# A change to a kernel

A Trainium2 kernel in raw Bass. Each change is traced through the code before it is run; then its result is given, and at the end why.

## The inputs

From the reference program:

~~~python
kernel_name = 'mk_metaformer_d1_conv_nchw512_r2_175e06'
~~~

The reference program's inputs, by name, type and shape:

~~~text
x: float32 [2, 256, 32, 32]
L0_conv_q_w1: float32 [128, 256]
L0_conv_q_g1: float32 [128]
L0_conv_q_b1: float32 [128]
L0_conv_q_w2: float32 [128, 128]
L0_conv_q_g2: float32 [128]
L0_conv_q_b2: float32 [128]
L0_conv_k_w1: float32 [128, 512]
L0_conv_k_g1: float32 [128]
L0_conv_k_b1: float32 [128]
L0_conv_k_w2: float32 [128, 128]
L0_conv_k_g2: float32 [128]
L0_conv_k_b2: float32 [128]
L0_conv_v_w: float32 [128, 512]
L0_conv_v_g: float32 [128]
L0_conv_v_b: float32 [128]
L0_conv_o_w: float32 [256, 128]
L0_conv_o_g: float32 [256]
L0_conv_o_b: float32 [256]
L0_ffn_Wg: float32 [256, 8]
L0_ffn_W1: float32 [8, 256, 1024]
L0_ffn_b1: float32 [8, 1024]
L0_ffn_W2: float32 [8, 1024, 256]
L0_ffn_b2: float32 [8, 256]
~~~

## The kernel

This version passes the check below. Parts that the changes do not touch are left out, as marked.

~~~python
from contextlib import ExitStack
import concourse.bass as bass
from concourse import mybir
F32 = mybir.dt.float32
F32R = mybir.dt.float32r
I32 = mybir.dt.int32
U32 = mybir.dt.uint32
ALU = mybir.AluOpType
ACT = mybir.ActivationFunctionType
AX = mybir.AxisListType
P = 128
B, C, N = 2, 256, 1024
TC = 128
KC = C // P
TOK = B * N
NBLK = TOK // P
UNIT = 512
UNITS = TOK // UNIT
BLKU = UNIT // P
E, H = 8, 1024
HJ = H // P
MBLK = TOK // P
LEAST = 2
BLOCKS = 2 * TOK // P + LEAST * E
# ... lines 25 to 31 stand in the diff
WCOLS = KC * H + HJ * C
PIECE = WCOLS // HJ
SCALE = float(TC) ** -0.5
CHAN_EPS, TOK_EPS, GATE_EPS = 1e-6, 1e-5, 1e-6
def metaformer_kernel(nc, x_cn_d, x_tok_d, q1_d, q2_d, k1_d, k2_d, v_d, o_d, aff_d, og_d, ob_d,
                      wg_d, w1_d, b1_d, w2_d, b2_d, out_d):
    ctx = ExitStack()
    with ctx:
        def sb(name, shape, dt=F32, stack=ctx):
            return stack.enter_context(nc.sbuf_tensor(name, shape, dt))
        def sem(name):
            return ctx.enter_context(nc.semaphore(name))
        xs_d = nc.dram_tensor("xn_rows", (TOK, ROW), F32, kind="Internal").ap()
        ident = sb("ident", [P, P])
        avg = sb("avg", [P, P])
        ones = sb("ones", [P, P])
# ... lines 48 to 54 stand in the diff
        eps_c = sb("eps_c", [P, 1])
        aff = sb("aff", [P, 10])
        w_g = sb("w_g", [P, KC, E])
        b1t = sb("b1t", [P, E * HJ])
# ... lines 59 to 61 left out
        with ExitStack() as s:
            xt2 = sb("xt2", [P, NBLK, KC, P], stack=s)
        s_raw = ctx.enter_context(ExitStack())
        w_raw = [w_raw0, sb("w_raw1", [P, WCOLS], stack=s_raw)]
# ... lines 66 to 86 left out
        w_hi = [sb(f"w_hi{i}", [P, WCOLS], F32R, s_w) for i in range(2)]
# ... lines 88 to 93 left out
            hot_r = sb("hot_r", [P, 2, HALF, P], F32R, s)
            hot_q = sb("hot_q", [P, 2, HALF, P], F32R, s)
# ... lines 96 to 107 left out
            ctx_hi = sb("ctx_hi", [P, UNIT], F32R, s_y)
            ctx_lo = sb("ctx_lo", [P, UNIT], F32R, s_y)
            o_tmp = sb("o_tmp", [P, 2, C], stack=s_y)
# ... lines 111 to 126 left out
        rinv = sb("rinv", [P, NBLK])
        bst = sb("bst", [P, NBLK, 6])
        mv = sb("mv", [P, NBLK, 2])
        rv = sb("rv", [P, NBLK])
        rhv = sb("rhv", [P, NBLK])
# ... lines 132 to 137 stand in the diff
        g1 = sb("g1", [P, HALF])
        top8 = sb("top8", [P, HALF, E])
# ... lines 140 to 143 left out
        scored = sb("scored", [P, 2, HALF, E])
        sel = sb("sel", [P, E, HALF])
# ... lines 146 to 158 stand in the diff
        posi = sb("posi", [P, 2, HALF], I32)
        qi = sb("qi", [P, 2, HALF], I32)
# ... lines 161 to 169 stand in the diff
        idx_in = sb("idx_in", [P, WIDE], U32)
        idx_out = sb("idx_out", [P, WIDE], U32)
        banks = ctx.enter_context(nc.psum_tensor("banks", [P, 8, 512], F32))
        x_loaded = [sem(f"x_loaded{u}") for u in range(UNITS)]
        conv_loaded = sem("conv_loaded")
        xtok_loaded = sem("xtok_loaded")
        bias_loaded = sem("bias_loaded")
# ... lines 177 to 182 stand in the diff
        centred = sem("centred")
        sq_ready = sem("sq_ready")
# ... lines 185 to 202 left out
        exp_done = sem("exp_done")
        t_ready = sem("t_ready")
        pt_hi_done = sem("pt_hi_done")
        pt_split = sem("pt_split")
        pv_ready = sem("pv_ready")
        ctx_hi_done = sem("ctx_hi_done")
        ctx_split = sem("ctx_split")
        o_ready = sem("o_ready")
        o_taken = sem("o_taken")
        x1_ready = sem("x1_ready")
        nmr_ready = sem("nmr_ready")
        xn2_ready = sem("xn2_ready")
        xt_ready = sem("xt_ready")
        xt_copied = sem("xt_copied")
        lg_ready = sem("lg_ready")
        shifted = sem("shifted")
        expd = sem("expd")
        scores_ready = sem("scores_ready")
# ... lines 221 to 229 stand in the diff
        x1_stored = sem("x1_stored")
        x_gathered = sem("x_gathered")
# ... lines 232 to 249 left out
        whi_done = sem("whi_done")
# ... lines 251 to 253 left out
        for b in range(B):
            u, w = 2 * b, 2 * b + 1
            PROJ += [("q1", u), ("q1", w), ("q2", u), ("q2", w), ("k1", u), ("v", u), ("k1", w),
# ... lines 257 to 268 stand in the diff
            odd = eng.value_load(starts[0:1, 2, e:e + 1], min_val=0, max_val=1)
            more = eng.value_load(starts[0:1, 3, e:e + 1], min_val=0, max_val=1)
            return t0, t1, odd, more
        def load_expert(sp, e):
# ... lines 273 to 278 left out
        def _(sp):
# ... lines 280 to 294 left out
            def store_rows(half):
                sp.wait_ge(xn2_ready, HALF * (half + 1))
                sp.wait_ge(scores_ready, half + 1)
                sp.dma_start(xs_d[half * HALF * P:(half + 1) * HALF * P, :].rearrange("(i p) c -> p i c", p=P),
                             xn2[:, half * HALF:(half + 1) * HALF, :]).then_inc(xs_stored, 16)
            store_rows(0)
# ... lines 301 to 307 stand in the diff
                load_expert(sp, e)
        @block.gpsimd
        def _(pool):
            pool.memset(ident[:, :], 0.0).then_inc(pool_step, 1)
            pool.memset(below[:, :], -1.0).then_inc(pool_step, 1)
            pool.memset(avg[:, :], 1.0 / C).then_inc(consts_made, 1)
            pool.memset(ones[:, :], 1.0).then_inc(consts_made, 1)
            pool.memset(eps_c[:, :], CHAN_EPS).then_inc(consts_made, 1)
            pool.wait_ge(pool_step, 2)
            pool.affine_select(out=ident[:, :], in_=ident[:, :], compare_op=ALU.not_equal, fill=1.0, base=0,
                               pattern=[[-1, P]], channel_multiplier=1).then_inc(consts_made, 1)
            pool.affine_select(out=below[:, :], in_=below[:, :], compare_op=ALU.is_ge, fill=0.0, base=0,
                               pattern=[[-1, P]], channel_multiplier=1).then_inc(consts_made, 1)
# ... lines 321 to 348 stand in the diff
                pool.wait_ge(idx_in_set, n + 1)
                pool.sem_inc(gathers_begun, 1)
                for i in range(WIDE):
# ... lines 352 to 362 left out
            pool.wait_ge(slots_ready, 1)
            pool.wait_ge(xs_stored, 32)
            gather(0)
            keep_scores(0)
# ... lines 367 to 372 stand in the diff
                pool.wait_ge(scores_moved, t + 1)
# ... lines 374 to 405 left out
            t1 = pool.value_load(starts[0:1, 0, E:E + 1], min_val=1, max_val=TMAX)
            pool.wait_ge(y_added, t1 * 32 + odd1 * 16 + 16)
# ... lines 408 to 414 stand in the diff
                if u >= 2:
# ... lines 416 to 461 left out
            def exp_row(r):
# ... lines 463 to 465 left out
                act.activation(prob[r % 2][:, :].rearrange("p (h m) -> p h m", h=2),
                               banks[:, 2 * (r % 2):2 * (r % 2) + 2, :], ACT.Exp, bias=rneg[:, r:r + 1], scale=SCALE,
                               accum_out=rsum[:, r:r + 1]).then_inc(exp_done, 1)
            def pt_high(r, h):
                g, i = divmod(r, BLKU)
                act.wait_ge(t_ready, 2 * r + h + 1)
                if g >= 2:
                    act.wait_ge(pv_ready, g - 1)
                act.activation(pt_hi[g % 2][:, 4 * h:4 * h + 4, i * P:(i + 1) * P],
                               banks[:, 4 + h, :].rearrange("p (m n) -> p m n", m=4), ACT.Copy
                               ).then_inc(pt_hi_done, 1)
            act.wait_ge(k_split, UNITS)
            def ctx_high(g):
# ... lines 479 to 485 stand in the diff
                    act.activation(xn2[:, i, 0:C], x1[:, i, :], ACT.Identity, bias=nmr[:, i:i + 1],
                                   scale=rstd_i[:, i:i + 1].bitcast(F32)).then_inc(xn2_ready, 1)
            def xt_copy(i):
                act.wait_ge(xt_ready, i + 1)
                act.activation(xt2[:, 2 * i:2 * i + 2, :, :],
                               banks[:, XT_BANK[i], :].rearrange("p (i k n) -> p i k n", i=2, k=KC), ACT.Copy
                               ).then_inc(xt_copied, 1)
# ... lines 493 to 513 stand in the diff
                               ).then_inc(xhi_done, 1)
            def tile(t, e, width, split):
                w = width * P
                for j in range(HJ):
                    act.wait_ge(l1_ready, t * HJ + (j + 1))
                    act.wait_ge(h_split, t * HJ + (j + 1))
# ... lines 520 to 546 left out
        def _(dve):
            steps = [0]
            def then(ins):
# ... lines 550 to 557 stand in the diff
                dve.tensor_tensor(c, c, banks[:, u:u + 1, :].broadcast_to([P, KC, UNIT]), ALU.subtract
# ... lines 559 to 615 left out
            def pt_low(r, h):
# ... lines 617 to 619 left out
                dve.tensor_tensor(pt_lo[g % 2][:, 4 * h:4 * h + 4, i * P:(i + 1) * P],
                                  banks[:, 4 + h, :].rearrange("p (m n) -> p m n", m=4), c.bitcast(F32),
                                  ALU.subtract).then_inc(pt_split, 1)
            def out_rows(g, pair):
                if pair == 0:
                    dve.wait_ge(exp_done, BLKU * (g + 1))
                    then(dve.reciprocal(rinv[:, g * BLKU:(g + 1) * BLKU], rsum[:, g * BLKU:(g + 1) * BLKU]))
# ... lines 627 to 633 stand in the diff
                        steps[0] += 1
                    else:
                        ins.then_inc(o_taken, 1)
                dve.wait_ge(o_taken, 2 * g + pair + 1)
                dve.wait_ge(dve_step, steps[0])
                for i in range(2):
                    k = g * BLKU + 2 * pair + i
                    dve.scalar_tensor_tensor(x1[:, k, :], o_tmp[:, i, :], 0.0, x1[:, k, :], ALU.max, ALU.add
                                             ).then_inc(x1_ready, 1)
                for i in range(2):
                    k = g * BLKU + 2 * pair + i
                    dve.wait_ge(x1_ready, k + 1)
                    dve.bn_stats(bst[:, k, :], x1[:, k, :]).then_inc(dve_step, 1)
                steps[0] += 2
                dve.wait_ge(dve_step, steps[0])
                for i in range(2):
                    k = g * BLKU + 2 * pair + i
# ... lines 651 to 674 stand in the diff
                dve.wait_ge(expd, half + 1)
                then(dve.tensor_reduce(g1[:, :], gate[:, :, :], AX.X, ALU.add))
                then(dve.reciprocal(g1[:, :], g1[:, :]))
                then(dve.tensor_tensor(gate[:, :, :], gate[:, :, :], g1[:, :].unsqueeze(2).broadcast_to(spread),
                                       ALU.mult))
                for i in range(HALF):
                    dve.max(top8[:, i, :], gate[:, i, :]).then_inc(dve_step, 1)
                steps[0] += HALF
                dve.wait_ge(dve_step, steps[0])
                for i in range(HALF):
                    dve.max_index(idx8[:, i, :], top8[:, i, :], gate[:, i, :]).then_inc(dve_step, 1)
                steps[0] += HALF
                dve.wait_ge(dve_step, steps[0])
                then(dve.tensor_copy(idxf[:, :, :], idx8[:, :, 0:2].rearrange("p i k -> p k i")))
                then(dve.tensor_tensor(hot_e[:, :, :, :], iota_e[:, :].unsqueeze(1).unsqueeze(1).broadcast_to(spread2),
                                       idxf[:, :, :].unsqueeze(3).broadcast_to(spread2), ALU.is_equal))
                dve.tensor_tensor(sel[:, :, :].rearrange("p e i -> p i e"), hot_e[:, 0, :, :], hot_e[:, 1, :, :],
                                  ALU.add).then_inc(sel_ready, 1)
                then(dve.tensor_tensor(g1[:, :], top8[:, :, 0], top8[:, :, 1], ALU.add))
                then(dve.tensor_scalar(g1[:, :], g1[:, :], GATE_EPS, None, ALU.add))
                then(dve.reciprocal(g1[:, :], g1[:, :]))
                then(dve.tensor_tensor(topg[:, :, :], top8[:, :, 0:2].rearrange("p i k -> p k i"),
                                       g1[:, :].unsqueeze(1).broadcast_to([P, 2, HALF]), ALU.mult))
                then(dve.tensor_tensor(scored[:, :, :, :], hot_e[:, :, :, :],
                                       topg[:, :, :].unsqueeze(3).broadcast_to(spread2), ALU.mult))
                dve.tensor_tensor(xn2[:, half * HALF:(half + 1) * HALF, C:], scored[:, 0, :, :], scored[:, 1, :, :],
# ... lines 701 to 709 stand in the diff
                dve.tensor_copy(run[half + 1][:, :], incl[:, :, HALF - 1]).then_inc(dve_step, 1)
                steps[0] += 1
                dve.tensor_tensor(rank[:, :, :], incl[:, :, :], bank[:, 0:E * HALF].rearrange("p (e i) -> p e i", e=E),
                                  ALU.add).then_inc(rank_taken, 1)
                dve.wait_ge(rank_taken, half + 1)
                then(dve.tensor_tensor(pos3[:, :, :, :], hot_e[:, :, :, :],
                                       rank[:, :, :].rearrange("p e i -> p i e").unsqueeze(1).broadcast_to(spread2),
                                       ALU.mult))
                then(dve.tensor_reduce(posf[:, :, :], pos3[:, :, :, :], AX.X, ALU.add))
                then(dve.tensor_copy(posi[:, :, :], posf[:, :, :]))
# ... lines 720 to 800 stand in the diff
                                  ALU.subtract).then_inc(x_split, 1)
            def tile(t, e, width, split):
                w = width * P
                for j in range(HJ):
                    dve.wait_ge(gelu_done, t * HJ + (j + 1 + RING))
# ... lines 806 to 824 left out
            for e in range(E):
                t0, t1, odd, more = expert_range(dve, e)
# ... lines 827 to 834 left out
        def _(pe):
            def product3(out, a_hi, a_lo, b_hi, b_lo, start, stop):
# ... lines 837 to 843 stand in the diff
                    ins = pe.matmul(banks[:, u, :], avg[:, :], x_cn[:, k, u * UNIT:(u + 1) * UNIT],
                                    start=k == 0, stop=k == KC - 1)
                ins.then_inc(mean_ready, 1)
            for u in range(UNITS):
                pe.wait_ge(sq_ready, u + 1)
                for k in range(KC):
                    ins = pe.matmul(banks[:, 4 + u, :], avg[:, :], sq[u % 2][:, k, :], start=k == 0, stop=k == KC - 1)
# ... lines 851 to 901 left out
            def scores(r):
# ... lines 903 to 910 left out
                for h in range(2):
                    kc = slice(h * UNIT, (h + 1) * UNIT)
                    ins = product3(banks[:, 2 * (r % 2) + h, :], q_hi[:, qc], q_lo[:, qc], k_hi[:, kc], k_lo[:, kc],
                                   True, True)
                ins.then_inc(s_ready, 1)
            def turn(r):
                pe.wait_ge(exp_done, r + 1)
                for h in range(2):
                    if r:
                        pe.wait_ge(pt_split, 2 * (r - 1) + h + 1)
                    for m in range(4):
                        ins = pe.transpose(banks[:, 4 + h, m * P:(m + 1) * P],
# ... lines 923 to 1016 stand in the diff
                    for k in range(KC):
                        ins = pe.transpose(banks[:, 6 + k, i * P:(i + 1) * P], xg[:, i, k * P:(k + 1) * P],
                                           ident[:, :])
                ins.then_inc(xg_turned, 1)
            def layer1(t, e, j, width):
                pe.wait_ge(gelu_done, t * HJ + (j + 1))
                w = width * P
                for k in range(KC):
                    c = slice(k * H + j * P, k * H + (j + 1) * P)
                    ins = product3(banks[:, j % RING, 0:w], w_hi[e % 2][:, c], w_lo[e % 2][:, c], x_hi[:, k, 0:w],
# ... lines 1027 to 1043 left out
            def tile(t, e, width):
# ... lines 1045 to 1049 left out
                    layer1(t, e, j, width)
                turn_x(t + 1)
                for j in range(HJ - RING, HJ):
                    layer2(t, e, j, width)
            pe.sem_inc(l2_done, HJ)
            turn_x(0)
            pe.wait_ge(starts_ready, 1)
            for e in range(E):
                t0, t1, odd, more = expert_range(pe, e)
                pe.wait_ge(w_split, HJ * (e + 1))
                with pe.If(odd):
# ... lines 1061 to 1086 left out
    out = nc.dram_tensor("out_rows", (TOK + TILE, C), F32, kind="ExternalOutput").ap()
# ... lines 1088 to 1090 left out
~~~

## The check

Each version is built for the chip and then run in the instruction-level simulator with its race detector on. The run must end, and the outputs must be finite and agree with the reference within bounds. A version can fail by a data race, a semaphore race, a deadlock, NaN or inf, wrong values, a read of memory that it has not written, or a refusal by the build. The simulator fills memory that was never written with NaN and refuses most reads of bytes that still belong to an earlier tile.

## Change 1, to the kernel above

~~~diff
--- before.py
+++ after.py
@@ -25,7 +25,8 @@
 TMAX = BLOCKS // 2
 WIDE = 3
 TILE = WIDE * P
-TILES = TMAX + MBLK // 2
+TILES = TMAX + 3
+SLOTS = TILES * WIDE
 HALF = NBLK // 2
 ROW = C + E
 RING = 4
@@ -48,7 +49,14 @@
         iota_r = sb("iota_r", [P, P])
         below = sb("below", [P, P])
         iota_e = sb("iota_e", [P, E])
-        iota_blk = sb("iota_blk", [P, E, MBLK])
+        own = sb("own", [P, E])
+        q_i = sb("q_i", [P, 1], I32)
+        k_i = sb("k_i", [P, 2], I32)
+        k_f = sb("k_f", [P, 2])
+        k_one = sb("k_one", [P, 1])
+        k_col = sb("k_col", [P, 1])
+        k_move = sb("k_move", [P, 1])
+        seg2 = sb("seg2", [P, 2, E + 1])
         seg = sb("seg", [P, E, HALF])
         token_id = sb("token_id", [P, NBLK])
         spare_row = sb("spare_row", [P, TILES, WIDE])
@@ -132,6 +140,7 @@
         ri0 = sb("ri0", [P, NBLK], I32)
         rstd_i = sb("rstd_i", [P, NBLK], I32)
         rt = sb("rt", [P, NBLK])
+        nmean = sb("nmean", [P, NBLK])
         nmr = sb("nmr", [P, NBLK])
         lg = sb("lg", [P, HALF, E])
         gate = sb("gate", [P, HALF, E])
@@ -146,13 +155,16 @@
         incl = sb("incl", [P, E, HALF])
         rank = sb("rank", [P, E, HALF])
         run = [sb(f"run{i}", [P, E]) for i in range(3)]
-        count = sb("count", [P, E])
-        over = sb("over", [P, E, MBLK])
-        blocks = sb("blocks", [P, E])
-        blocks_i = sb("blocks_i", [P, E], I32)
-        parts_i = sb("parts_i", [P, 2, E], I32)
-        parts = sb("parts", [P, 2, E])
-        parts_b = sb("parts_b", [P, 2, E])
+        blocks_i = sb("blocks_i", [P, 2, E], I32)
+        parts_i = sb("parts_i", [P, 3, E], I32)
+        parts = sb("parts", [P, 3, E + 1])
+        before = sb("before", [P, 2, E + 1])
+        odd_m = sb("odd_m", [P, E])
+        scrap = sb("scrap", [P, 2, E])
+        col_a = sb("col_a", [P, 1])
+        col_z = sb("col_z", [P, 1])
+        col_q = sb("col_q", [P, 1])
+        place = sb("place", [P, SLOTS])
         starts = sb("starts", [1, 4, E + 1], I32)
         pos3 = sb("pos3", [P, 2, HALF, E])
         posf = sb("posf", [P, 2, HALF])
@@ -161,9 +173,7 @@
         ri = sb("ri", [P, 2, HALF], I32)
         qf = sb("qf", [P, 2, HALF])
         rf = sb("rf", [P, 2, HALF])
-        slot_local = sb("slot_local", [P, E * MBLK + 1])
-        slot_id = sb("slot_id", [P, TILES, WIDE])
-        row_f = sb("row_f", [P, TILES, WIDE])
+        slot_t = sb("slot_t", [P, P])
         empty = sb("empty", [P, TILES, WIDE])
         row_in = sb("row_in", [P, TILES, WIDE], U32)
         row_out = sb("row_out", [P, TILES, WIDE], U32)
@@ -177,6 +187,9 @@
         w_loaded = [sem(f"w_loaded{i}") for i in range(2)]
         consts_made = sem("consts_made")
         pool_step = sem("pool_step")
+        newton_step = sem("newton_step")
+        guess_ready = sem("guess_ready")
+        rq_ready = sem("rq_ready")
         dve_step = sem("dve_step")
         act_step = sem("act_step")
         mean_ready = sem("mean_ready")
@@ -221,9 +234,12 @@
         sel_ready = sem("sel_ready")
         rank_ready = sem("rank_ready")
         rank_taken = sem("rank_taken")
-        hot_ready = sem("hot_ready")
+        hot_r_ready = sem("hot_r_ready")
+        hot_q_ready = sem("hot_q_ready")
         inv_ready = sem("inv_ready")
         inv_taken = sem("inv_taken")
+        place_ready = sem("place_ready")
+        table_ready = sem("table_ready")
         starts_ready = sem("starts_ready")
         slots_ready = sem("slots_ready")
         xs_stored = sem("xs_stored")
@@ -257,12 +273,11 @@
                      ("v", w), ("k2", u), ("k2", w)]
         AT = {item: n for n, item in enumerate(PROJ)}
         GROUPS = NBLK // BLKU
-        XT_STEP = [4 * (i // 2) + 11 + i % 2 for i in range(NBLK // 2)]
-        XT_BANK = [7] * 6 + [0, 1]
-        STEPS = XT_STEP[-1] + 1
-        LG_STEP, LG_BANK = (17, STEPS), (7, 2)
-        RANK_STEP, RANK_BANK = (19, STEPS), (7, 3)
-        INV_STEP, INV_BANK = (21, STEPS), (7, 4)
+        XT_STEP = [11, 12, 15, 16]
+        CTX_BANK = [6, 6, 6, 0]
+        O_BANK = [7, 7, 7, 7, 7, 1, 2, 3]
+        XT_BANK = [7, 7, 7, 7, 5, 6, 0, 1]
+        LG_COL, RANK_COL, INV_BANK, TABLE_BANK = (0, 64), (128, 256), 7, 2
         def expert_range(eng, e):
             t0 = eng.value_load(starts[0:1, 0, e:e + 1], min_val=0, max_val=TMAX)
             t1 = eng.value_load(starts[0:1, 0, e + 1:e + 2], min_val=1, max_val=TMAX)
@@ -301,7 +316,7 @@
             sp.wait_ge(x1_ready, NBLK)
             sp.dma_start(out_d[0:TOK, :].rearrange("(i p) c -> p i c", p=P), x1[:, :, :]).then_inc(x1_stored, 16)
             store_rows(1)
-            sp.wait_ge(lg_ready, 2)
+            sp.wait_ge(lg_ready, NBLK // 2)
             load_expert(sp, 1)
             for e in range(2, E):
                 sp.wait_ge(w_split, HJ * (e - 1))
@@ -321,28 +336,62 @@
             io = dict(allow_small_or_imprecise_dtypes=True)
             pool.iota(iota_r[:, :], [[1, P]], base=0, channel_multiplier=0, **io).then_inc(consts_made, 1)
             pool.iota(iota_e[:, :], [[1, E]], base=0, channel_multiplier=0, **io).then_inc(consts_made, 1)
-            pool.iota(iota_blk[:, :, :], [[0, E], [P, MBLK]], base=0, channel_multiplier=0, **io
-                      ).then_inc(consts_made, 1)
-            pool.memset(slot_local[:, P:], 0.0).then_inc(consts_made, 1)
+            pool.iota(q_i[:, :], [[0, 1]], base=0, channel_multiplier=1).then_inc(consts_made, 1)
             pool.memset(seg[:, :, :], 1.0).then_inc(pool_step, 1)
-            pool.wait_ge(pool_step, 3)
+            pool.memset(seg2[:, :, :], 1.0).then_inc(pool_step, 1)
+            pool.memset(own[:, :], 1.0).then_inc(pool_step, 1)
+            pool.wait_ge(pool_step, 5)
             pool.memset(seg[:, :, 0:1], 0.0).then_inc(consts_made, 1)
+            pool.memset(seg2[:, :, 0:1], 0.0).then_inc(consts_made, 1)
+            pool.memset(parts[:, :, 0:1], 0.0).then_inc(consts_made, 1)
+            pool.memset(starts[:, :, :], 0).then_inc(consts_made, 1)
+            pool.affine_select(out=own[:, :], in_=own[:, :], compare_op=ALU.is_ge, fill=0.0, base=0,
+                               pattern=[[-MBLK, E]], channel_multiplier=1).then_inc(pool_step, 1)
+            pool.wait_ge(pool_step, 6)
+            pool.affine_select(out=own[:, :], in_=own[:, :], compare_op=ALU.is_ge, fill=0.0, base=MBLK - 1,
+                               pattern=[[MBLK, E]], channel_multiplier=-1).then_inc(consts_made, 1)
             pool.iota(run[0][:, :], [[TOK, E]], base=0, channel_multiplier=0, **io).then_inc(consts_made, 1)
-            pool.memset(slot_id[:, :, :], 0.0).then_inc(consts_made, 1)
             pool.iota(token_id[:, :], [[P, NBLK]], base=1, channel_multiplier=1, **io).then_inc(consts_made, 1)
             pool.iota(spare_row[:, :, :],
                       [[0, TILES], [P, WIDE]], base=TOK + 1, channel_multiplier=1, **io).then_inc(consts_made, 1)
             pool.wait_ge(xtok_loaded, 16)
             pool.dma_start(out_d[TOK:TOK + TILE, :].rearrange("(i p) c -> p i c", p=P),
                            x1[:, 0:WIDE, :]).then_inc(y_added, 16)
-            pool.wait_ge(pv_ready, GROUPS)
-            pool.wait_ge(w_loaded[0], 32)
-            for k in range(HJ):
+            steps = [0]
+            def then(ins):
+                steps[0] += 1
+                ins.then_inc(newton_step, 1)
+                pool.wait_ge(newton_step, steps[0])
+            def inverse_std(g):
+                c = slice(g * BLKU, (g + 1) * BLKU)
+                y = rstd_i[:, c].bitcast(F32)
+                pool.wait_ge(guess_ready, g + 1)
+                for _ in range(3):
+                    then(pool.tensor_tensor(rt[:, c], y, rhv[:, c], ALU.mult))
+                    then(pool.tensor_tensor(rt[:, c], rt[:, c], y, ALU.mult))
+                    then(pool.tensor_scalar(rt[:, c], rt[:, c], 1.5, None, ALU.add))
+                    then(pool.tensor_tensor(y, rt[:, c], y, ALU.mult))
+                pool.tensor_tensor(nmr[:, c], nmean[:, c], y, ALU.mult).then_inc(nmr_ready, 1)
+            def w_low(k):
                 c = slice(k * PIECE, (k + 1) * PIECE)
-                pool.tensor_copy(w_hi[0][:, c], w_raw[0][:, c]).then_inc(whi_done, 1)
                 pool.wait_ge(whi_done, k + 1)
                 pool.tensor_tensor(w_lo[0][:, c], w_raw[0][:, c], w_hi[0][:, c].bitcast(F32),
                                    ALU.subtract).then_inc(w_split, 1)
+            def row_hots(half):
+                pool.wait_ge(rq_ready, half + 1)
+                if half:
+                    pool.wait_ge(inv_ready, half)
+                for i in range(HALF):
+                    pool.tensor_scalar(hot_r[:, 0, i, :], iota_r[:, :], rf[:, 0, i:i + 1], None, ALU.is_equal
+                                       ).then_inc(hot_r_ready, 1)
+            for g in range(GROUPS):
+                inverse_std(g)
+            for k in range(HJ // 2):
+                w_low(k)
+            row_hots(0)
+            for k in range(HJ // 2, HJ):
+                w_low(k)
+            row_hots(1)
             def gather(n):
                 pool.tensor_copy(idx_in[:, :], row_in[:, bass.ds(n, 1), :].rearrange("p a w -> p (a w)")
                                  ).then_inc(idx_in_set, 1)
@@ -367,6 +416,7 @@
             move_scores(0)
             pool.wait_ge(xg_turned, 1)
             gather(1)
+            pool.wait_ge(slots_ready, 2)
             pool.wait_ge(x1_stored, 16)
             pool.wait_ge(starts_ready, 1)
             def tile(t, e, block, width):
@@ -408,7 +458,7 @@
             pool.wait_ge(x_gathered, (t1 + 2) * (16 * WIDE))
         @block.scalar
         def _(act):
-            act.wait_ge(consts_made, 14)
+            act.wait_ge(consts_made, 16)
             act.wait_ge(conv_loaded, 16 * 10)
             for u in range(UNITS):
                 act.wait_ge(centred, u + 1)
@@ -479,7 +529,7 @@
                 act.wait_ge(pv_ready, g + 1)
                 if g:
                     act.wait_ge(o_ready, 2 * g)
-                act.activation(ctx_hi[:, :], banks[:, 6, :], ACT.Copy).then_inc(ctx_hi_done, 1)
+                act.activation(ctx_hi[:, :], banks[:, CTX_BANK[g], :], ACT.Copy).then_inc(ctx_hi_done, 1)
             def token_norm(g):
                 act.wait_ge(nmr_ready, g + 1)
                 for i in range(g * BLKU, (g + 1) * BLKU):
@@ -493,21 +543,36 @@
             def gate_exp(half):
                 act.wait_ge(shifted, half + 1)
                 act.activation(gate[:, :, :], lg[:, :, :], ACT.Exp).then_inc(expd, 1)
-            for step in range(STEPS):
-                if 1 <= step <= NBLK:
+            def w_high(k):
+                act.wait_ge(pv_ready, GROUPS)
+                act.wait_ge(w_loaded[0], 32)
+                c = slice(k * PIECE, (k + 1) * PIECE)
+                act.activation(w_hi[0][:, c], w_raw[0][:, c], ACT.Copy).then_inc(whi_done, 1)
+            for step in range(NBLK + 1):
+                if step:
                     pt_high(step - 1, 0)
                     pt_high(step - 1, 1)
                 if step < NBLK:
                     exp_row(step)
-                if step >= 8 and step % 4 == 0 and step // 4 - 2 < GROUPS:
+                if step in (8, 12, 16):
                     ctx_high(step // 4 - 2)
-                if step == LG_STEP[0]:
-                    gate_exp(0)
-                if step >= 10 and (step - 10) % 4 == 0 and (step - 10) // 4 < GROUPS:
+                if step in (10, 14):
                     token_norm((step - 10) // 4)
                 if step in XT_STEP:
                     xt_copy(XT_STEP.index(step))
+            ctx_high(3)
+            token_norm(2)
+            xt_copy(4)
+            xt_copy(5)
+            gate_exp(0)
+            for k in range(HJ):
+                w_high(k)
+            token_norm(3)
+            xt_copy(6)
+            xt_copy(7)
             gate_exp(1)
+            act.wait_ge(inv_ready, 2)
+            act.activation(slot_t[:, :], banks[:, INV_BANK, 0:P], ACT.Copy).then_inc(inv_taken, 1)
             def x_high(n):
                 act.wait_ge(xg_turned, n + 1)
                 act.activation(x_hi[:, :, :], banks[:, 6:8, 0:TILE], ACT.Copy
@@ -550,8 +615,15 @@
                 steps[0] += 1
                 ins.then_inc(dve_step, 1)
                 dve.wait_ge(dve_step, steps[0])
+            dve.wait_ge(consts_made, 16)
+            then(dve.tensor_scalar(k_i[:, 0:1], q_i[:, :], MBLK - 1, None, ALU.bitwise_and))
+            then(dve.tensor_scalar(k_i[:, 1:2], k_i[:, 0:1], 1, None, ALU.logical_shift_right))
+            then(dve.tensor_copy(k_f[:, :], k_i[:, :]))
+            then(dve.tensor_tensor(k_col[:, :], k_f[:, 0:1], k_f[:, 1:2], ALU.add))
+            dve.tensor_scalar(k_one[:, :], k_f[:, 0:1], 1.0, None, ALU.add).then_inc(dve_step, 1)
+            steps[0] += 1
+            then(dve.tensor_scalar(k_move[:, :], k_col[:, :], -1.0, 2.0, ALU.mult, ALU.add))
             dve.wait_ge(conv_loaded, 16 * 10)
-            dve.wait_ge(consts_made, 14)
             for u in range(UNITS):
                 c = x_cn[:, :, u * UNIT:(u + 1) * UNIT]
                 dve.wait_ge(mean_ready, u + 1)
@@ -627,7 +699,7 @@
                 dve.wait_ge(o_ready, 2 * g + pair + 1)
                 for i in range(2):
                     k = g * BLKU + 2 * pair + i
-                    ins = dve.scalar_tensor_tensor(o_tmp[:, i, :], banks[:, 7, i * C:(i + 1) * C], rinv[:, k:k + 1],
+                    ins = dve.scalar_tensor_tensor(o_tmp[:, i, :], banks[:, O_BANK[2 * g + pair], i * C:(i + 1) * C], rinv[:, k:k + 1],
                                                    ob[:, :], ALU.mult, ALU.add)
                     if i == 0:
                         ins.then_inc(dve_step, 1)
@@ -651,24 +723,20 @@
                     dve.bn_aggr(mv[:, k, :], bst[:, k, :]).then_inc(dve_step, 1)
                 steps[0] += 2
                 dve.wait_ge(dve_step, steps[0])
-            def inverse_std(g):
+            def guess_std(g):
                 c = slice(g * BLKU, (g + 1) * BLKU)
-                y = rstd_i[:, c].bitcast(F32)
                 then(dve.tensor_scalar(rv[:, c], mv[:, c, 1], TOK_EPS, None, ALU.add))
                 dve.tensor_scalar(rhv[:, c], rv[:, c], -0.5, None, ALU.mult).then_inc(dve_step, 1)
-                steps[0] += 1
+                dve.tensor_scalar(nmean[:, c], mv[:, c, 0], -1.0, None, ALU.mult).then_inc(dve_step, 1)
+                steps[0] += 2
                 then(dve.tensor_scalar(ri0[:, c], rv[:, c].bitcast(I32), 1, None, ALU.logical_shift_right))
-                then(dve.tensor_scalar(rstd_i[:, c], ri0[:, c], -1.0, float(0x5F3759DF), ALU.mult, ALU.add))
-                for _ in range(3):
-                    then(dve.tensor_tensor(rt[:, c], y, rhv[:, c], ALU.mult))
-                    then(dve.tensor_tensor(rt[:, c], rt[:, c], y, ALU.mult))
-                    then(dve.scalar_tensor_tensor(y, rt[:, c], 1.5, y, ALU.add, ALU.mult))
-                dve.scalar_tensor_tensor(nmr[:, c], mv[:, c, 0], -1.0, y, ALU.mult, ALU.mult).then_inc(nmr_ready, 1)
+                dve.tensor_scalar(rstd_i[:, c], ri0[:, c], -1.0, float(0x5F3759DF), ALU.mult, ALU.add
+                                  ).then_inc(guess_ready, 1)
             spread = [P, HALF, E]
             spread2 = [P, 2, HALF, E]
             def route_gates(half):
-                dve.wait_ge(lg_ready, half + 1)
-                lgp = banks[:, LG_BANK[half], 0:HALF * E].rearrange("p (i e) -> p i e", e=E)
+                dve.wait_ge(lg_ready, HALF // 2 * (half + 1))
+                lgp = banks[:, 4, LG_COL[half]:LG_COL[half] + HALF * E].rearrange("p (i e) -> p i e", e=E)
                 then(dve.tensor_reduce(g1[:, :], lgp, AX.X, ALU.max))
                 dve.tensor_tensor(lg[:, :, :], lgp, g1[:, :].unsqueeze(2).broadcast_to(spread), ALU.subtract
                                   ).then_inc(shifted, 1)
@@ -701,9 +769,11 @@
                                   ALU.add).then_inc(scores_ready, 1)
             def route_ranks(half):
                 dve.wait_ge(rank_ready, half + 1)
-                bank = banks[:, RANK_BANK[half], :]
+                bank = banks[:, 4, RANK_COL[half]:RANK_COL[half] + 2 * E * HALF]
+                if half:
+                    dve.wait_ge(hot_r_ready, HALF)
                 then(dve.tensor_tensor_scan(incl[:, :, :].rearrange("p e i -> p (e i)"),
-                                            seg[:, :, :].rearrange("p e i -> p (e i)"), bank[:, E * HALF:2 * E * HALF],
+                                            seg[:, :, :].rearrange("p e i -> p (e i)"), bank[:, E * HALF:],
                                             0.0, ALU.mult, ALU.add))
                 then(dve.tensor_tensor(incl[:, :, :], incl[:, :, :], run[half][:, :].unsqueeze(2)
                                        .broadcast_to([P, E, HALF]), ALU.add))
@@ -720,81 +790,82 @@
                 then(dve.tensor_scalar(qi[:, :, :], posi[:, :, :], 7, None, ALU.logical_shift_right))
                 then(dve.tensor_scalar(ri[:, :, :], posi[:, :, :], P - 1, None, ALU.bitwise_and))
                 then(dve.tensor_copy(qf[:, :, :], qi[:, :, :]))
-                then(dve.tensor_copy(rf[:, :, :], ri[:, :, :]))
+                dve.tensor_copy(rf[:, :, :], ri[:, :, :]).then_inc(rq_ready, 1)
+            def column_hots(half):
                 if half:
                     dve.wait_ge(inv_ready, half)
-                for k in range(2):
+                for k in (1, 0):
                     for i in range(HALF):
                         b = half * HALF + i
-                        dve.tensor_scalar(hot_r[:, k, i, :], iota_r[:, :], rf[:, k, i:i + 1], None, ALU.is_equal
-                                          ).then_inc(hot_ready, 1)
+                        if k == 1:
+                            dve.tensor_scalar(hot_r[:, 1, i, :], iota_r[:, :], rf[:, 1, i:i + 1], None, ALU.is_equal
+                                              ).then_inc(dve_step, 1)
+                            steps[0] += 1
                         dve.tensor_scalar(hot_q[:, k, i, :], iota_r[:, :], qf[:, k, i:i + 1], token_id[:, b:b + 1],
-                                          ALU.is_equal, ALU.mult).then_inc(hot_ready, 1)
-            def take_inverse(half):
-                dve.wait_ge(inv_ready, half + 1)
-                flat = slot_local[:, 0:P]
-                if half == 0:
-                    dve.tensor_copy(flat, banks[:, INV_BANK[0], 0:P]).then_inc(inv_taken, 1)
-                else:
-                    dve.wait_ge(inv_taken, 1)
-                    dve.tensor_tensor(flat, flat, banks[:, INV_BANK[1], 0:P], ALU.add).then_inc(inv_taken, 1)
+                                          ALU.is_equal, ALU.mult).then_inc(hot_q_ready, 1)
             dve.wait_ge(xtok_loaded, 16)
             dve.wait_ge(y_added, 16)
-            for step in range(STEPS):
+            def context_low(g):
+                dve.wait_ge(ctx_hi_done, g + 1)
+                dve.tensor_tensor(ctx_lo[:, :], banks[:, CTX_BANK[g], :], ctx_hi[:, :].bitcast(F32),
+                                  ALU.subtract).then_inc(ctx_split, 1)
+            for step in range(NBLK + 1):
                 if step < NBLK:
                     row_max(step)
-                if 1 <= step <= NBLK:
+                if step:
                     pt_low(step - 1, 0)
                     pt_low(step - 1, 1)
-                if step >= 8 and step % 4 == 0 and step // 4 - 2 < GROUPS:
-                    g = step // 4 - 2
-                    dve.wait_ge(ctx_hi_done, g + 1)
-                    dve.tensor_tensor(ctx_lo[:, :], banks[:, 6, :], ctx_hi[:, :].bitcast(F32),
-                                      ALU.subtract).then_inc(ctx_split, 1)
-                if step == LG_STEP[0]:
-                    route_gates(0)
-                if step == RANK_STEP[0]:
-                    route_ranks(0)
-                if step == INV_STEP[0]:
-                    take_inverse(0)
-                if step >= 9 and step % 4 in (1, 2) and step // 4 - 2 < GROUPS:
+                if step in (8, 12, 16):
+                    context_low(step // 4 - 2)
+                if step in (9, 10, 13, 14):
                     out_rows(step // 4 - 2, step % 4 - 1)
-                    if step % 4 == 2:
-                        inverse_std(step // 4 - 2)
-            route_gates(1)
-            route_ranks(1)
-            then(dve.tensor_tensor(count[:, :], run[2][:, :], run[0][:, :], ALU.subtract))
-            then(dve.tensor_tensor(over[:, :, :], count[:, :].unsqueeze(2).broadcast_to([P, E, MBLK]),
-                                   iota_blk[:, :, :], ALU.is_gt))
-            then(dve.tensor_reduce(blocks[:, :], over[:, :, :], AX.X, ALU.add))
-            then(dve.tensor_scalar(blocks_i[:, :], blocks[:, :], float(LEAST), None, ALU.max))
-            then(dve.tensor_scalar(parts_i[:, 0, :], blocks_i[:, :], 1, None, ALU.logical_shift_right))
-            then(dve.tensor_scalar(parts_i[:, 1, :], blocks_i[:, :], 1, None, ALU.bitwise_and))
-            then(dve.tensor_copy(parts[:, :, :], parts_i[:, :, :]))
-            pa, pb = parts, parts_b
-            for sh in (1, 2, 4):
-                then(dve.tensor_copy(pb[:, :, 0:sh], pa[:, :, 0:sh]))
-                then(dve.tensor_tensor(pb[:, :, sh:], pa[:, :, sh:], pa[:, :, :E - sh], ALU.add))
-                pa, pb = pb, pa
-            then(dve.memset(starts[0:1, :, :], 0))
-            then(dve.tensor_copy(starts[0:1, 2, 0:E], parts_i[0:1, 1, :]))
-            then(dve.tensor_scalar(starts[0:1, 3, 0:E], parts_i[0:1, 0, :], 1.0, None, ALU.is_gt))
-            dve.tensor_copy(starts[0:1, 0:2, 1:], pa[0:1, :, :]).then_inc(starts_ready, 1)
+                if step in (10, 14):
+                    guess_std(step // 4 - 2)
+            out_rows(2, 0)
+            out_rows(2, 1)
+            guess_std(2)
+            context_low(3)
+            out_rows(3, 0)
+            out_rows(3, 1)
+            guess_std(3)
+            for half in range(2):
+                route_gates(half)
+                route_ranks(half)
+                column_hots(half)
+            then(dve.scalar_tensor_tensor(blocks_i[:, 0, :], run[2][:, :], float(P - 1), run[0][:, :],
+                                          ALU.add, ALU.subtract))
+            then(dve.tensor_scalar(blocks_i[:, 1, :], blocks_i[:, 0, :], 7, None, ALU.logical_shift_right))
+            then(dve.tensor_scalar(parts_i[:, 2, :], blocks_i[:, 1, :], float(LEAST), None, ALU.max))
+            dve.tensor_scalar(parts_i[:, 0, :], parts_i[:, 2, :], 1, None, ALU.logical_shift_right
+                              ).then_inc(dve_step, 1)
+            steps[0] += 1
+            then(dve.tensor_scalar(parts_i[:, 1, :], parts_i[:, 2, :], 1, None, ALU.bitwise_and))
+            then(dve.tensor_copy(parts[:, :, 1:], parts_i[:, :, :]))
+            then(dve.tensor_tensor_scan(before[:, :, :].rearrange("p a e -> p (a e)"),
+                                        seg2[:, :, :].rearrange("p a e -> p (a e)"),
+                                        parts[:, 0:2, :].rearrange("p a e -> p (a e)"), 0.0, ALU.mult, ALU.add))
+            dve.scalar_tensor_tensor(scrap[:, 0, :], before[:, 0, 0:E], float(WIDE), own[:, :], ALU.mult, ALU.mult,
+                                     accum_out=col_a[:, :]).then_inc(dve_step, 1)
+            steps[0] += 1
+            then(dve.tensor_tensor(odd_m[:, :], parts[:, 1, 1:], parts[:, 2, 1:], ALU.mult))
+            then(dve.scalar_tensor_tensor(scrap[:, 1, :], odd_m[:, :], 1.0, own[:, :], ALU.mult, ALU.mult,
+                                          accum_out=col_z[:, :]))
+            then(dve.tensor_scalar(col_z[:, :], col_z[:, :], k_one[:, :], k_move[:, :], ALU.is_equal, ALU.mult))
+            then(dve.tensor_scalar(col_q[:, :], col_z[:, :], col_a[:, :], k_col[:, :], ALU.add, ALU.add))
+            dve.tensor_scalar(place[:, :], iota_r[:, 0:SLOTS], col_q[:, :], None, ALU.is_equal
+                              ).then_inc(place_ready, 1)
+            dve.tensor_copy(starts[0:1, 2, 0:E], parts_i[0:1, 1, :]).then_inc(dve_step, 1)
+            dve.tensor_scalar(starts[0:1, 3, 0:E], parts_i[0:1, 0, :], 1.0, None, ALU.is_gt).then_inc(dve_step, 1)
+            steps[0] += 2
+            dve.wait_ge(dve_step, steps[0])
+            dve.tensor_copy(starts[0:1, 0:2, :], before[0:1, :, :]).then_inc(starts_ready, 1)
+            dve.wait_ge(table_ready, 1)
+            table = banks[:, TABLE_BANK, 0:SLOTS].rearrange("p (t w) -> p t w", w=WIDE)
+            dve.tensor_scalar(row_in[:, :, :], table, -1.0, 0.0, ALU.add, ALU.max).then_inc(slots_ready, 1)
+            then(dve.scalar_tensor_tensor(empty[:, :, :], table, 0.0, spare_row[:, :, :], ALU.is_equal, ALU.mult))
+            dve.scalar_tensor_tensor(row_out[:, :, :], table, -1.0, empty[:, :, :], ALU.add, ALU.add
+                                     ).then_inc(slots_ready, 1)
             dve.wait_ge(starts_ready, 1)
-            take_inverse(1)
-            dve.wait_ge(inv_taken, 2)
-            for e in range(E):
-                t0, _, odd, _ = expert_range(dve, e)
-                then(dve.tensor_copy(slot_id[:, bass.ds(t0, 1), :].rearrange("p a w -> p (a w)"),
-                                     slot_local[:, e * MBLK:e * MBLK + WIDE]))
-                then(dve.tensor_copy(slot_id[:, bass.ds(t0 + 1, MBLK // 2 - 1), 0:2],
-                                     slot_local[:, bass.ds(odd + (e * MBLK + 2), MBLK - 2)]
-                                     .rearrange("p (a w) -> p a w", w=2)))
-            then(dve.tensor_scalar(row_f[:, :, :], slot_id[:, :, :], -1.0, 0.0, ALU.add, ALU.max))
-            then(dve.tensor_copy(row_in[:, :, :], row_f[:, :, :]))
-            then(dve.scalar_tensor_tensor(empty[:, :, :], slot_id[:, :, :], 0.0, spare_row[:, :, :], ALU.is_equal, ALU.mult))
-            then(dve.scalar_tensor_tensor(row_f[:, :, :], slot_id[:, :, :], -1.0, empty[:, :, :], ALU.add, ALU.add))
-            dve.tensor_copy(row_out[:, :, :], row_f[:, :, :]).then_inc(slots_ready, 1)
             def x_low(n):
                 dve.wait_ge(xhi_done, n + 1)
                 dve.tensor_tensor(x_lo[:, :, :], banks[:, 6:8, 0:TILE], x_hi[:, :, :].bitcast(F32),
@@ -837,7 +908,7 @@
                 pe.matmul(out, a_hi, b_hi, start=start, stop=False)
                 pe.matmul(out, a_hi, b_lo, start=False, stop=False)
                 return pe.matmul(out, a_lo, b_hi, start=False, stop=stop)
-            pe.wait_ge(consts_made, 14)
+            pe.wait_ge(consts_made, 16)
             for u in range(UNITS):
                 pe.wait_ge(x_loaded[u], 16)
                 for k in range(KC):
@@ -923,94 +994,124 @@
                                            prob[r % 2][:, (4 * h + m) * P:(4 * h + m + 1) * P], ident[:, :])
                     ins.then_inc(t_ready, 1)
             def context(g, quarter):
+                if quarter % 2 == 0:
+                    pe.wait_ge(pt_split, 2 * BLKU * (g + 1) - 1 + quarter // 2)
                 if quarter == 0:
-                    pe.wait_ge(pt_split, 2 * BLKU * (g + 1))
-                    if g:
+                    if g == 3:
+                        pe.wait_ge(exp_done, NBLK - 1)
+                    elif g:
                         pe.wait_ge(ctx_split, g)
                 v_hi, v_lo = vt[g // 2]
                 for m in (2 * quarter, 2 * quarter + 1):
-                    ins = product3(banks[:, 6, :], v_hi[:, m, :], v_lo[:, m, :],
+                    ins = product3(banks[:, CTX_BANK[g], :], v_hi[:, m, :], v_lo[:, m, :],
                                    pt_hi[g % 2][:, m, :], pt_lo[g % 2][:, m, :], m == 0, m == 7)
                 if quarter == 3:
                     ins.then_inc(pv_ready, 1)
             def out_conv(g, pair):
                 n = 2 * g + pair
                 pe.wait_ge(ctx_split, g + 1)
-                if pair:
+                if n in (1, 3):
                     pe.wait_ge(o_taken, n)
-                elif g == 1:
-                    pe.wait_ge(xt_copied, 2)
-                elif g == 2:
-                    pe.wait_ge(shifted, 1)
-                elif g == 3:
-                    pe.wait_ge(inv_taken, 1)
+                elif n in (2, 4):
+                    pe.wait_ge(xt_copied, n)
+                elif n >= 5:
+                    pe.wait_ge(exp_done, NBLK)
                 for i in range(2):
                     c = slice((2 * pair + i) * P, (2 * pair + i + 1) * P)
-                    ins = product3(banks[:, 7, i * C:(i + 1) * C], ctx_hi[:, c], ctx_lo[:, c],
+                    ins = product3(banks[:, O_BANK[n], i * C:(i + 1) * C], ctx_hi[:, c], ctx_lo[:, c],
                                    wo_hi[:, :], wo_lo[:, :], True, True)
                 ins.then_inc(o_ready, 1)
             def turn_tokens(i):
                 pe.wait_ge(xn2_ready, 2 * i + 2)
                 if i in (0, 2):
                     pe.wait_ge(o_taken, i + 2)
-                elif i in (1, 3, 5):
+                elif i in (1, 3):
                     pe.wait_ge(xt_copied, i)
                 elif i == 4:
-                    pe.wait_ge(rank_taken, 1)
+                    pe.wait_ge(pt_split, 2 * NBLK)
+                elif i == 5:
+                    pe.wait_ge(ctx_split, 3)
+                elif i == 6:
+                    pe.wait_ge(ctx_split, 4)
+                else:
+                    pe.wait_ge(o_taken, 6)
                 for j in range(2):
                     for k in range(KC):
                         ins = pe.transpose(banks[:, XT_BANK[i], (KC * j + k) * P:(KC * j + k + 1) * P],
                                            xn2[:, 2 * i + j, k * P:(k + 1) * P], ident[:, :])
                 ins.then_inc(xt_ready, 1)
-            def logits(half):
-                pe.wait_ge(xt_copied, HALF // 2 * (half + 1))
-                for i in range(HALF):
+            def logits(n):
+                pe.wait_ge(xt_copied, n + 1)
+                if n == 0:
+                    pe.wait_ge(pt_split, 2 * NBLK)
+                half = n // (HALF // 2)
+                for i in (2 * n, 2 * n + 1):
+                    c = LG_COL[half] + i % HALF * E
                     for k in range(KC):
-                        ins = pe.matmul(banks[:, LG_BANK[half], i * E:(i + 1) * E], xt2[:, half * HALF + i, k, :],
-                                        w_g[:, k, :], start=k == 0, stop=k == KC - 1)
+                        ins = pe.matmul(banks[:, 4, c:c + E], xt2[:, i, k, :], w_g[:, k, :], start=k == 0,
+                                        stop=k == KC - 1)
                 ins.then_inc(lg_ready, 1)
             def ranks(half):
                 pe.wait_ge(sel_ready, half + 1)
-                if half == 0:
-                    pe.wait_ge(o_taken, 6)
                 chosen = sel[:, :, :].rearrange("p e i -> p (e i)")
-                bank = banks[:, RANK_BANK[half], :]
-                pe.matmul(bank[:, 0:E * HALF], below[:, :], chosen, start=True, stop=True)
-                pe.matmul(bank[:, E * HALF:2 * E * HALF], ones[:, :], chosen, start=True, stop=True
+                c = RANK_COL[half]
+                pe.matmul(banks[:, 4, c:c + E * HALF], below[:, :], chosen, start=True, stop=True)
+                pe.matmul(banks[:, 4, c + E * HALF:c + 2 * E * HALF], ones[:, :], chosen, start=True, stop=True
                           ).then_inc(rank_ready, 1)
             def inverse(half):
                 if half == 0:
-                    pe.wait_ge(xt_copied, 6)
+                    pe.wait_ge(o_taken, 5)
                 for m in range(2 * HALF):
                     k, i = divmod(m, HALF)
-                    pe.wait_ge(hot_ready, 2 * (2 * HALF * half + m + 1))
-                    ins = pe.matmul(banks[:, INV_BANK[half], 0:P], hot_r[:, k, i, :], hot_q[:, k, i, :],
-                                    start=m == 0, stop=m == 2 * HALF - 1)
+                    k = 1 - k
+                    pe.wait_ge(hot_q_ready, 2 * HALF * half + m + 1)
+                    if k == 0:
+                        pe.wait_ge(hot_r_ready, HALF * half + i + 1)
+                    ins = pe.matmul(banks[:, INV_BANK, 0:P], hot_q[:, k, i, :], hot_r[:, k, i, :],
+                                    start=half == 0 and m == 0, stop=half == 1 and m == 2 * HALF - 1)
                 ins.then_inc(inv_ready, 1)
             pe.wait_ge(proj_out, len(PROJ))
             pe.wait_ge(gbias_ready, B)
             pe.wait_ge(vt_split, UNITS)
             pe.wait_ge(wo_split, 1)
-            for step in range(STEPS):
+            for step in range(NBLK + 1):
                 if step < NBLK:
                     scores(step)
-                if 1 <= step <= NBLK:
+                if step:
                     turn(step - 1)
-                if step == LG_STEP[0]:
-                    logits(0)
-                if step == RANK_STEP[0]:
-                    ranks(0)
-                if step == INV_STEP[0]:
-                    inverse(0)
-                if 5 <= step < 5 + NBLK:
+                if step >= 5:
                     context((step - 5) // 4, (step - 5) % 4)
-                if step >= 9 and step % 4 in (1, 2) and step // 4 - 2 < GROUPS:
+                if step in (9, 10, 13, 14):
                     out_conv(step // 4 - 2, step % 4 - 1)
                 if step in XT_STEP:
                     turn_tokens(XT_STEP.index(step))
-            logits(1)
+            context(3, 0)
+            context(3, 1)
+            out_conv(2, 0)
+            out_conv(2, 1)
+            context(3, 2)
+            context(3, 3)
+            logits(0)
+            out_conv(3, 0)
+            out_conv(3, 1)
+            for n in range(1, 4):
+                logits(n)
+            turn_tokens(4)
+            turn_tokens(5)
+            ranks(0)
+            logits(4)
+            logits(5)
+            turn_tokens(6)
+            turn_tokens(7)
+            logits(6)
+            logits(7)
+            inverse(0)
             ranks(1)
             inverse(1)
+            pe.wait_ge(inv_taken, 1)
+            pe.wait_ge(place_ready, 1)
+            pe.matmul(banks[:, TABLE_BANK, 0:SLOTS], slot_t[:, :], place[:, :], start=True, stop=True
+                      ).then_inc(table_ready, 1)
             def turn_x(n):
                 pe.wait_ge(x_gathered, (n + 1) * (16 * WIDE))
                 for i in range(WIDE):
~~~

### Trace

1. In diff order:
 - Constants: `TILES` 32 to 27, new `SLOTS` = 81.
 - Buffers: `iota_blk`, `over`, `slot_local`, `slot_id` go. `own`, `k_*`, `seg2`, `before`, `place`, `slot_t` and `nmean` arrive.
 - Semaphores: `newton_step`, `guess_ready`, `rq_ready`, split hot semaphores, `place_ready`, `table_ready`.
 - Banks: new `CTX_BANK`, `O_BANK`, `XT_BANK`. All logits and ranks move to bank 4 by columns, the inverse to bank 7, the table to bank 2.
 - SP: `lg_ready` now waits for 8.
 - Pool: new constants, Newton steps, `w_lo` and row hots; waits for `slots_ready` 2.
 - ACT: `w_high`, a reordered tail, the `slot_t` copy.
 - DVE: k constants, `guess_std`, `column_hots`, table arithmetic.
 - PE: reordered tail, one accumulation for the inverse, a table matmul.

2. Does `consts_made` reach 16? avg, ones, eps_c, ident and below make 5; iota_r, iota_e and q_i make 8; seg, seg2, parts and starts make 12; own, run[0], token_id and spare_row make 16. `pool_step`: ident 1, below 2, seg/seg2/own 5, first `own` select 6. The waits for 5 and 6 match their increments. `own[p,e]` is 1 for 16e <= p <= 16e+15.

3. Is the new table layout right? The position is 2048e + rank, so q = 16e + k. `k_col` = k + k//2 gives 0,1,3,4,6: pairs in the first two columns of each tile. For odd n only, k+1 == n adds 2 - `k_col`, so the last block goes to column 2 of the expert's first tile. With n=3 the blocks land at 0,1,2; with n=5 at 0,1,3,4,2. Blocks past n hold zeros and add zero. The tile starts from `before` are 0, then prefix sums, because `seg2` is zero at column 0 of both rows. The order of blocks within an expert may differ from the old one, but every token stays present. Σ floor(n/2) <= 24, and a gather at t1+1 <= 25 lies inside 27. The arithmetic closes.

4. Do the operand directions of the inverse agree? `matmul(..., hot_q, hot_r)` gives [q, r]. With `slot_t` as the stationary operand, the table is [r, column], as `row_in` needs. `slot_t` is written by ACT after `inv_ready` 2, and PE waits for `inv_taken` 1. `place` is [128, 81] and 81 fp32 fit a bank. The block count is (count + 127) >> 7, raised to 2, which matches the old count of started blocks.

5. Does the inverse's open group survive? Half 0 starts it and half 1 continues. Between them PE issues only `ranks(1)`, on bank 4. The Trainium skill's PSUM page states that a first-matmul flag clears written bits per bank, so bank 7 is untouched. From the attention loop on, the earlier users of bank 7 are O 0..4, covered by `o_taken` 5, and XT 0..3, whose copies the earlier logits waited for.

6. Bank reuse in the tail. `context(3)` on bank 0 waits `exp_done` 15, so row 14, the last even row, is consumed. O 5..7 on banks 1,2,3 wait `exp_done` 16. XT 4 on bank 5 waits `pt_split` 32; XT 5 on bank 6 waits `ctx_split` 3; XT 6 on bank 0 waits `ctx_split` 4; XT 7 on bank 1 waits `o_taken` 6. The table in bank 2 follows `place_ready`, which DVE issues after the last `out_rows`. These close.

7. Does anything deadlock? PE's logits 0..3 need `xt_copied` 4, given by ACT at step 16. ACT then runs `ctx_high(3)`, which needs `pv_ready` 4 and `o_ready` 6; both come from PE work before logits(0). `token_norm(2)` needs Pool's third group, fed by DVE's `guess_std(2)` ahead of `context_low(3)`. ACT's `gate_exp(0)` needs `shifted` 1. Pool's `w_low` needs ACT's `w_high`, which waits for nothing later on Pool. `row_hots(0)` needs DVE's `route_ranks(0)`. No cycle appears.

8. Hot buffers: `rf` is rewritten in half 1 only after `hot_r_ready` 8, and both writers of half 1 wait `inv_ready` 1. PE reads k=1 first: its `hot_q_ready` count follows the `hot_r[:, 1, i]` write on DVE's FIFO queue. For k=0 PE also waits `hot_r_ready`. Accounted for.

9. Bank 4 is now shared by logits of both halves (columns 0:64, 64:128) and ranks of both (128:256, 256:384). First, half 0: DVE reads the logits after `lg_ready` 4. PE meanwhile turns tokens into banks 5 and 6, and `ranks(0)` waits `sel_ready` 1, raised after both logit reads. No overlap there.

10. Next, what orders `logits(4)` against DVE's rank reads? PE issues `ranks(0)`, whose last matmul raises `rank_ready` to 1. DVE then runs `tensor_tensor_scan(... bank[:, E * HALF:])` on columns 192:256 of bank 4, and later the `rank` add on columns 128:192, which raises `rank_taken`. PE's next instruction is `logits(4)`, whose only wait is `pe.wait_ge(xt_copied, n + 1)`, i.e. 5; the bank guard sits under `if n == 0`.

11. Could `xt_copied` 5 be late enough to hide this? ACT issues `xt_copy(4)` and `xt_copy(5)` before `gate_exp(0)`. The selection that gates `ranks(0)` needs `expd` 1 from that `gate_exp(0)`. So counts 5 and 6 are already there, and logits 4 and 5 follow the rank matmuls with no stall, writing columns 64..95 of bank 4 as DVE starts its scan of it. `rank_taken` is waited for only by DVE; the removed code had PE wait for it in `turn_tokens(4)` and put half 1's logits in bank 2.

12. Do disjoint columns save it? The PSUM page says TensorE writes and VectorE reads in one bank and quadrant collide even at disjoint columns, and that guarding must be by bank and quadrant. All 128 partitions are used on both sides, and `start=k == 0` also touches the bank's written bits. Bytes do not overlap, so only a detector that goes by bank sees it; the check counts a bank conflict as a data race.

13. `logits(6)` and (7) wait for later tokens but likewise not for `rank_taken`. For half 1, `ranks(1)` waits `sel_ready` 2, so it is ordered.

14. Weighing: values, counts and waits elsewhere hold. The unordered PE write and DVE read of bank 4 around `ranks(0)`/`logits(4)` is met on practically every schedule. The forecast is a data race reported as a PSUM bank conflict.

Verdict before the run: it fails with a data race (chance of passing: 24 in 100).

### Result

The version failed with a data race.

~~~text
PsumBankConflict: PSUM bank conflict (core 0): DVE READ(banks) and the earlier PE WRITE(banks) both use PSUM bank 4, partitions 0-31, and nothing orders them: the earlier instruction is PE instruction #490 and engine DVE is only synchronized with PE instructions through #482.
Prior Instruction I-8267 :  PE Matmult out=[dt.float32@banks_set+2136:[[4096, 128], [1, 8]]] in=[dt.float32@w_g_set+8:[[16, 128], [1, 8]], dt.float32@xt2_set+2944:[[4096, 128], [1, 128]]] start_tensor_calc=False stop_tensor_calc=True tile_size=(128, 128) tile_position=(0, 0)  update:S[lg_ready]++1
Current Instruction I-5286 : DVE TensorScalarPtr wait:S[rank_ready]>=1 out=[dt.float32@incl_set:[[64, 128], [1, 64]]] in=[dt.float32@seg_set:[[64, 128], [1, 64]], 0, dt.float32@banks_set+2240:[[4096, 128], [1, 64]]] op0=AluOpType.mult reverse0=False op1=AluOpType.add reverse1=False apply_transpose=False is_tensor_scalar_addr=False is_scalar_tensor_tensor=True is_tensor_tensor_scan=True negate_second_output=False  update:S[dve_step]++1
~~~

## Trying a fix

Steps 10 to 12 found this: PE #490 is `logits(5)`'s last matmul (bank 4, column 88), eight past #482, the last of `ranks(0)`; DVE's scan reads column 192. `logits(4)` lacks a `rank_taken` wait. Likewise, `column_hots` reads DVE-written `rf` without waiting for `rq_ready`.

~~~diff
--- before.py
+++ after.py
@@ -793,4 +793,5 @@
                 dve.tensor_copy(rf[:, :, :], ri[:, :, :]).then_inc(rq_ready, 1)
             def column_hots(half):
+                dve.wait_ge(rq_ready, half + 1)
                 if half:
                     dve.wait_ge(inv_ready, half)
@@ -1046,4 +1047,6 @@
                     pe.wait_ge(pt_split, 2 * NBLK)
                 half = n // (HALF // 2)
+                if n == HALF // 2:
+                    pe.wait_ge(rank_taken, 1)
                 for i in (2 * n, 2 * n + 1):
                     c = LG_COL[half] + i % HALF * E
~~~

`rank_taken` 1 follows both DVE reads of the half 0 ranks, and PE's queue carries that order to `logits(5)` through `logits(7)`. DVE reaches it needing only `rank_ready` 1, so no cycle forms. The `rq_ready` wait lets each `rf` copy land before its scalar reads, and its count matches one increment per half. The remaining risk is a later fault in the table or the left-out expert loop. Chance of passing: 82 in 100.

The patched version passed the check.

The run confirms that the two waits together pass the check; the patched version was not run on a chip. The `rank_taken` wait cures the reported conflict by ordering half 1's logits after both rank reads, and keeps the packing in bank 4. It gives up the overlap of `logits(4)` and `logits(5)` with those reads. The `rq_ready` wait was not tested alone, so the run does not prove it was needed.

## Why change 1 failed

The deciding rule is the PSUM page's: engines must be kept apart by bank and quadrant, even at disjoint columns. Before the change half 0's ranks were in bank 7 and half 1's logits in bank 2, and `turn_tokens(4)`, the next user of bank 7, waited for `rank_taken`. By that page a real overlap raises PSUM_COLLISION with wrong reads, so a chip is at risk too; not run.

The trace in hindsight. The forecast was right. Steps 10 to 12 decided it: no PE wait on the rank reads, the copies already counted, and the bank rule.

Step 8 ends "Accounted for", which is false. `dve.tensor_copy(rf[:, :, :], ri[:, :, :])` raises only `rq_ready`, and `column_hots` then reads `rf[:, 1, i:i + 1]` as a pointer scalar with no DVE wait. Before the change that copy went through `then`, which waits. The Vector engine page says such a read can be stale on the same engine. The patched version adds `dve.wait_ge(rq_ready, half + 1)`. Step 14's "values, counts and waits elsewhere hold" is therefore false as well. Whether the checker would report this was not run.

To carry over. When results are packed into one PSUM bank by columns, check that any two accesses by different engines to the same bank and quadrant are ordered, reads and writes alike, by a wait of their own or through a chain of other waits and queue order. Check too that where DVE reads its own earlier result, DVE waits for that write first, even when the semaphore attached to the write was meant for another engine.
